# A change to a kernel

A Trainium2 kernel in Tile. Each change is traced through the code before it is run; then its result is given, and at the end why.

## The reference

~~~python
import numpy as np
import jax
import jax.numpy as jnp
def _softmax(x, axis=-1):
    return jax.nn.softmax(x, axis=axis)
def _gelu(x):
    return jax.nn.gelu(x, approximate=True)
def _silu(x):
    return jax.nn.silu(x)
def _sigmoid(x):
    return jax.nn.sigmoid(x)
def _layernorm(x, axis=-1, eps=1e-5):
    m = jnp.mean(x, axis=axis, keepdims=True)
    v = jnp.var(x, axis=axis, keepdims=True)
    return (x - m) / jnp.sqrt(v + eps)
def _scatter_add(tgt, idx, src, axis=0):
    return tgt.at[idx].add(src)
def _segment_sum(src, seg, n):
    return jax.ops.segment_sum(src, seg, n)
kernel_name = 'mk_adj_preln_d2_adj_256_83421f'
def setup_inputs(seed: int = 0):
    np.random.seed(seed)
    _w = jnp.asarray
    def _rec_inputs():
        import jax
        import jax.numpy as jnp
        _gk = jax.random.key(seed)
        x = -0.0005207 + 1.001 * jax.random.normal(jax.random.fold_in(_gk, 1), (8, 2048, 256), jnp.float32)
        _a = jax.random.bernoulli(jax.random.fold_in(_gk, 2), 0.015625, (2048, 2048))
        _a = jnp.logical_or(_a, jnp.swapaxes(_a, -1, -2))
        _a = jnp.logical_or(_a, jnp.eye(2048, dtype=bool))
        adj = _a.astype(jnp.int32)
        return x, adj
    x, adj = _rec_inputs()
    def _L0_gnn_setup():
        import jax, jax.numpy as jnp
        import numpy as np
        import math
        CHUNK = 256
        NUM_HEADS = 4
        EPS = 1e-05
        key = jax.random.key(seed)
        ks = jax.random.split(key, 12)
        B, N, F = (4, 2048, 256)
        x = jax.random.normal(ks[0], (B, N, F), dtype=jnp.float32)
        adj_matrix = jax.random.randint(ks[1], (N, N), 0, 2, dtype=jnp.int32)
        s = 1.0 / math.sqrt(F)
        Wq = jax.random.normal(ks[2], (F, F), dtype=jnp.float32) * s
        bq = jnp.zeros((F,), dtype=jnp.float32)
        Wk = jax.random.normal(ks[3], (F, F), dtype=jnp.float32) * s
        bk = jnp.zeros((F,), dtype=jnp.float32)
        Wv = jax.random.normal(ks[4], (F, F), dtype=jnp.float32) * s
        bv = jnp.zeros((F,), dtype=jnp.float32)
        Wo = jax.random.normal(ks[5], (F, F), dtype=jnp.float32) * s
        bo = jnp.zeros((F,), dtype=jnp.float32)
        gamma = jnp.ones((F,), dtype=jnp.float32)
        beta = jnp.zeros((F,), dtype=jnp.float32)
        return {'x': x, 'adj_matrix': adj_matrix, 'Wq': Wq, 'bq': bq, 'Wk': Wk, 'bk': bk, 'Wv': Wv, 'bv': bv, 'Wo': Wo, 'bo': bo, 'gamma': gamma, 'beta': beta}
    _L0_gnn_all = _L0_gnn_setup()
    _L0_gnn_in = {k: v for k, v in _L0_gnn_all.items() if k in ('Wq', 'bq', 'Wk', 'bk', 'Wv', 'bv', 'Wo', 'bo', 'gamma', 'beta', )}
    del _L0_gnn_all
    def _L1_gnn_setup():
        import jax, jax.numpy as jnp
        import numpy as np
        IN_DIM = 256
        OUT_DIM = 64
        NUM_HEADS = 4
        ALPHA = 0.2
        NEG_INF = -9000000000000000.0
        key = jax.random.key(seed)
        k1, k2, k3, k4 = jax.random.split(key, 4)
        B, N = (4, 2048)
        h = jax.random.normal(k1, (B, N, IN_DIM), dtype=jnp.float32)
        adj = jax.random.randint(k2, (N, N), 0, 2, dtype=jnp.int32)
        W = jax.random.normal(k3, (IN_DIM, NUM_HEADS * OUT_DIM), dtype=jnp.float32) * (1.0 / np.sqrt(IN_DIM))
        a = jax.random.normal(k4, (2 * OUT_DIM,), dtype=jnp.float32) * (1.0 / np.sqrt(2 * OUT_DIM))
        return {'h': h, 'adj': adj, 'W': W, 'a': a}
    _L1_gnn_all = _L1_gnn_setup()
    _L1_gnn_in = {k: v for k, v in _L1_gnn_all.items() if k in ('W', 'a', )}
    del _L1_gnn_all
    return {
        "x": x,
        "adj": adj,
        "L0_gnn_Wq": _L0_gnn_in["Wq"],
        "L0_gnn_bq": _L0_gnn_in["bq"],
        "L0_gnn_Wk": _L0_gnn_in["Wk"],
        "L0_gnn_bk": _L0_gnn_in["bk"],
        "L0_gnn_Wv": _L0_gnn_in["Wv"],
        "L0_gnn_bv": _L0_gnn_in["bv"],
        "L0_gnn_Wo": _L0_gnn_in["Wo"],
        "L0_gnn_bo": _L0_gnn_in["bo"],
        "L0_gnn_gamma": _L0_gnn_in["gamma"],
        "L0_gnn_beta": _L0_gnn_in["beta"],
        "L1_gnn_W": _L1_gnn_in["W"],
        "L1_gnn_a": _L1_gnn_in["a"],
    }
def reference(x, adj, L0_gnn_Wq, L0_gnn_bq, L0_gnn_Wk, L0_gnn_bk, L0_gnn_Wv, L0_gnn_bv, L0_gnn_Wo, L0_gnn_bo, L0_gnn_gamma, L0_gnn_beta, L1_gnn_W, L1_gnn_a):
    import jax
    import jax.numpy as jnp
    def _L0_gnn_ref(x, adj_matrix, Wq, bq, Wk, bk, Wv, bv, Wo, bo, gamma, beta):
        import jax, jax.numpy as jnp
        import numpy as np
        import math
        CHUNK = 256
        NUM_HEADS = 4
        EPS = 1e-05
        B, N, Fin = x.shape
        H = NUM_HEADS
        Dout = Wq.shape[0]
        Dh = Dout // H
        Nc = N // CHUNK
        q = (x @ Wq.T + bq).reshape(B, N, H, Dh).transpose(0, 2, 1, 3)
        k = (x @ Wk.T + bk).reshape(B, N, H, Dh).transpose(0, 2, 1, 3)
        v = (x @ Wv.T + bv).reshape(B, N, H, Dh).transpose(0, 2, 1, 3)
        kc = k.reshape(B, H, Nc, CHUNK, Dh)
        vc = v.reshape(B, H, Nc, CHUNK, Dh)
        scores = jnp.einsum('bhnd,bhjcd->bhnjc', q, kc) / jnp.sqrt(jnp.asarray(Dh, dtype=q.dtype))
        scores = jnp.clip(scores, -10.0, 10.0)
        mask = adj_matrix.reshape(N, Nc, CHUNK)[None, None]
        scores = jnp.where(mask == 0, jnp.asarray(-10.0, scores.dtype), scores)
        attn = jax.nn.softmax(scores, axis=-1)
        ctx = jnp.einsum('bhnjc,bhjcd->bhnd', attn, vc)
        ctx = ctx.transpose(0, 2, 1, 3).reshape(B, N, Dout)
        out = ctx @ Wo.T + bo
        out = out + x
        mu = jnp.mean(out, axis=-1, keepdims=True)
        var = jnp.mean(jnp.square(out - mu), axis=-1, keepdims=True)
        out = (out - mu) * jax.lax.rsqrt(var + EPS) * gamma + beta
        return out
    def _L1_gnn_ref(h, adj, W, a):
        import jax, jax.numpy as jnp
        import numpy as np
        IN_DIM = 256
        OUT_DIM = 64
        NUM_HEADS = 4
        ALPHA = 0.2
        NEG_INF = -9000000000000000.0
        B, N, _ = h.shape
        H, D = (NUM_HEADS, OUT_DIM)
        q = (h @ W).reshape(B, N, H, D)
        a_src, a_dst = (a[:D], a[D:])
        e_src = jnp.einsum('bnhd,d->bnh', q, a_src)
        e_dst = jnp.einsum('bnhd,d->bnh', q, a_dst)
        e = e_src[:, :, None, :] + e_dst[:, None, :, :]
        e = jnp.where(e >= 0, e, ALPHA * e)
        mask = (adj > 0)[None, :, :, None]
        e = jnp.where(mask, e, NEG_INF)
        attn = jax.nn.softmax(e, axis=2)
        h_prime = jnp.einsum('bijh,bjhd->bihd', attn, q)
        return jax.nn.elu(h_prime.reshape(B, N, H * D))
    h = jnp.maximum(_layernorm(x, axis=-1), 0.0)
    x = x + _L0_gnn_ref(h, adj, L0_gnn_Wq, L0_gnn_bq, L0_gnn_Wk, L0_gnn_bk, L0_gnn_Wv, L0_gnn_bv, L0_gnn_Wo, L0_gnn_bo, L0_gnn_gamma, L0_gnn_beta)
    h = jnp.maximum(_layernorm(x, axis=-1), 0.0)
    x = x + _L1_gnn_ref(h, adj, L1_gnn_W, L1_gnn_a)
    return x
_drawn_inputs = setup_inputs
def setup_inputs(seed=0):
    import zlib
    import numpy as np
    out = dict(_drawn_inputs(seed))
    spreads = {'L0_gnn_bq': (0.0, 0.8),
     'L0_gnn_bk': (0.0, 0.8),
     'L0_gnn_bv': (0.0, 0.1),
     'L0_gnn_bo': (0.0, 0.401),
     'L0_gnn_gamma': (1.0, 0.2),
     'L0_gnn_beta': (0.0, 0.1)}
    factors = {'L1_gnn_a': 4.396}
    for name, (base, spread) in spreads.items():
        noise = np.random.default_rng([zlib.crc32(name.encode()), seed]).standard_normal(out[name].shape)
        drawn = base * np.exp(spread * noise) if base else spread * noise
        out[name] = jnp.asarray(drawn.astype(out[name].dtype))
    for name, factor in factors.items():
        out[name] = (out[name] * factor).astype(out[name].dtype)
    return out
~~~

## The kernel

This version passes the check below. Parts that the changes do not touch are left out, as marked.

~~~python
from contextlib import ExitStack
import concourse.bass as bass
import concourse.tile as tile
from concourse import mybir
from concourse.masks import make_identity
from concourse._compat import with_exitstack
F32 = mybir.dt.float32
BF16 = mybir.dt.bfloat16
I32 = mybir.dt.int32
FP8 = mybir.dt.float8e5
AF = mybir.ActivationFunctionType
ALU = mybir.AluOpType
PSUM = bass.MemoryType.PSUM
P = 128
# ... lines 15 to 19 left out
def bcast(ap, axis, n):
    ap = ap.unsqueeze(axis)
    shape = list(ap.shape)
    shape[axis] = n
    return ap.broadcast_to(shape)
def mean_rstd(nc, small, mv, n, tag):
    rstd = small.tile([P, n], F32, tag=tag, name=tag)
    nc.vector.tensor_scalar(rstd, mv[:, :, 1], EPS, None, ALU.add)
    nc.scalar.activation(rstd, rstd, AF.Sqrt)
    nc.vector.reciprocal(rstd, rstd)
    return rstd
def row_stats(nc, small, mv, row):
    st = small.tile([P, 6], F32, tag="st", name="st")
    nc.vector.bn_stats(st, row)
    nc.vector.bn_aggr(mv, st)
@with_exitstack
def layers(
    ctx, tc, x, adj, Wq, bq, Wk, bk, Wv, bv, Wo, bo, gamma, beta, W, a, x1, out, ident, dram, verdict
):
    nc = tc.nc
    B, N, F = x.shape
    H = 4
    DH = F // H
    QB = 512
    HALF = 2 * QB
    NQB = N // QB
    NKT = N // P
    NCH = N // 256
    NT = QB // P
    FC = F // P
    const = ctx.enter_context(tc.tile_pool(name="const_l", bufs=1))
    big = ctx.enter_context(tc.tile_pool(name="big", bufs=2))
    small = ctx.enter_context(tc.tile_pool(name="small", bufs=2))
    ctx.enter_context(tc.manual_schedule())
    first_layer = ctx.enter_context(ExitStack())
    weights_of = first_layer.enter_context(tc.tile_pool(name="first_e", bufs=10))
    psum = first_layer.enter_context(tc.tile_pool(name="first_psum", bufs=1, space=PSUM))
    rest = []
    def pair(dtype=F32):
        n = QB if dtype == F32 else 2 * QB
        return psum.tile([P, 2, n], dtype, tag="big", name="big", bufs=3)
# ... lines 61 to 67 stand in the diff
        xb = big.tile([P, NT, F], F32, tag="x", name="x", bufs=3)
        queue.dma_start(xb, rows[blk * QB : (blk + 1) * QB, :].rearrange("(t p) f -> p t f", p=P))
        return xb
    def ahead(rows, queue):
        coming = load(rows, 0, queue)
        for blk in range(NQB):
            xb = coming
            if blk + 1 < NQB:
                coming = load(rows, blk + 1, queue)
            yield xb
    power = const.tile([P, 1], F32, tag="power", name="power")
    nc.vector.memset(power, -0.5)
    def norms():
        rstd = small.tile([P, NKT], F32, tag="rstd", name="rstd", bufs=3)
        off = small.tile([P, NKT], F32, tag="off", name="off", bufs=3)
        return rstd, off
    def roots(mv, rstd, off, of):
        nc.gpsimd.tensor_scalar(rstd[:, of], mv[:, of, 1], EPS, None, ALU.add)
        nc.gpsimd.tensor_tensor(rstd[:, of], rstd[:, of], power.broadcast_to([P, of.stop - of.start]), ALU.pow)
        nc.gpsimd.tensor_scalar(off[:, of], mv[:, of, 0], -1.0, None, ALU.mult)
        nc.gpsimd.tensor_tensor(off[:, of], off[:, of], rstd[:, of], ALU.mult)
    def normal(xb, blk, two, norm):
        rstd, off = norm
        hs = []
        for t in (2 * two, 2 * two + 1):
            n = blk * NT + t
            h = big.tile([P, F], F32, tag="h", name="h", bufs=3)
            nc.scalar.activation(
                h, xb[:, t, :], AF.Relu, scale=rstd[:, n : n + 1], bias=off[:, n : n + 1]
            )
            hs.append(h)
        return hs
    def narrow(to, lhsT, rhs, start, stop):
        for j in range(0, P, 32):
            nc.tensor.matmul(to[j : j + 32], lhsT[:, j : j + 32], rhs, start=start, stop=stop)
    def flip(to, tile):
        nc.tensor.transpose(to, tile, ident)
    def turn(hs, two, hT):
        ps = aux().rearrange("p (t c r) -> p c t r", t=2, c=FC)
        for u in range(2):
            for c in range(FC):
                flip(ps[:, c, u, :], hs[u][:, c * P : (c + 1) * P])
        nc.scalar.copy(
            hT[:, :, two * 256 : (two + 1) * 256].rearrange("p c (t r) -> p c t r", t=2), ps
        )
    def block_turned(xb, blk, norm, hT):
        hs = normal(xb, blk, 0, norm)
        yield True
        turn(hs, 0, hT)
        hs = normal(xb, blk, 1, norm)
        yield
        turn(hs, 1, hT)
        yield
    def sides(rhs, two, hT):
        ps = aux().rearrange("p (t f) -> p t f", t=2)
        for u in range(2):
            t = 2 * two + u
            for ic in range(FC):
                narrow(
                    ps[:, u, :],
                    hT[:, ic, t * P : (t + 1) * P],
# ... lines 129 to 133 left out
    aside = []
    quiet = []
    here = [-3]
    def later(k=1):
        n = here[0]
        while here[0] < n + k:
            yield False
# ... lines 141 to 148 left out
    def advance(all_of=True, mask_first=False):
        moved = all_of and tick()
        for steps_of in sorted(aside, key=lambda steps_of: mask_first and steps_of is not all_limits):
            got = next(steps_of, aside)
            if got is aside:
                aside.remove(steps_of)
            moved = moved or got is not False
            if got is None:
                if here[0] < 0:
                    aside.append(aside.pop(aside.index(steps_of)))
                break
        return moved
    def drain(until=lambda: False):
        while not until() and advance():
            pass
    limit = const.tile([P, NQB, NKT, QB], FP8, tag="limit", name="limit")
    below = const.tile([P, NQB, 2 * NT], I32, tag="below", name="below")
    made = []
    identb = const.tile([P, P], BF16, tag="identb", name="identb")
# ... lines 168 to 172 left out
    def limits():
        parts = [(qb, t, half) for qb in range(NQB) for t in range(NT) for half in range(2)]
        def fetch(k):
            qb, t, half = parts[k]
# ... lines 177 to 180 left out
        def cast(k):
            m = masks[:, k % 2, :]
            nc.scalar.copy(m, raws[k])
            qb, t, half = parts[k]
# ... lines 185 to 192 left out
        for k, (qb, t, half) in enumerate(parts):
# ... lines 194 to 213 left out
    def block(b, blk, xb, turned, qs, ks, vs):
        def due(*slots):
            return b == 0 or here[0] >= first_of(b) + slots[blk]
        while not due(*TURN):
            yield False
        hT = big.tile([P, FC, QB], F32, tag="hT", name="hT", bufs=1)
# ... lines 220 to 258 left out
    def batch(b):
        qkv[b] = ([], [], [])
        rstd, off = norm_of[b] = norms()
        mv = small.tile([P, NKT, 2], F32, tag="mv", name="mv", bufs=1)
        ready, turned = [], []
# ... lines 264 to 267 left out
        def statistics():
            for blk in range(NQB):
# ... lines 270 to 275 left out
                xb = load(x[b], blk)
# ... lines 277 to 284 left out
        for blk in range(NQB):
# ... lines 286 to 332 left out
        ps = aux()[:, :F]
# ... lines 334 to 339 left out
    def scores(qb, kt, hp, qs, ks):
        ps = pair()
# ... lines 342 to 350 left out
        e = weights_of.tile([P, 2, QB], F32, tag="E", name="E")
        nc.vector.scalar_tensor_tensor(
            e, ps, -0.5, bcast(limit[:, qb, kt, :], 1, 2), ALU.max, ALU.min
        )
        return e
    def exponential(e):
        nc.scalar.activation(e, e, AF.Exp, scale=0.25 * EDGE)
    def weigh(kt, part, es, vs, both, first):
        for h in range(H):
            mine = slice(h * DH + 32 * part, h * DH + 32 * part + 32)
            nc.tensor.matmul(
                both[part][32 * h : 32 * h + 32, :],
                vs[kt // NT][:, kt % NT, mine],
# ... lines 364 to 372 left out
    def divide(sums):
        s = big.tile([P, QB], F32, tag="s", name="s", bufs=1)
        nc.scalar.copy(s, sums)
        got = small.tile([P, 16], F32, tag="sum", name="sum")
        nc.sync.dma_start(got, s[0:P:32, :].rearrange("h (j i) -> h j i", i=16))
        return got
    def spread(got):
        nc.vector.reciprocal(got, got)
        held = dram.tile([H, QB], F32, tag="inv", name="inv", bufs=3)
        nc.sync.dma_start(held.rearrange("h (j i) -> (h j) i", i=16), got)
        r = big.tile([P, QB], F32, tag="r", name="r", bufs=1)
        for h in range(H):
            nc.sync.dma_start(r[32 * h : 32 * h + 32, :], held[h, :].partition_broadcast(32))
        return r
    def accumulate(acc, both, r, first):
        to = acc if first else heads_tile("c", "c")
        for part in range(2):
            nc.vector.tensor_tensor(to[:, part, :], both[part], r, ALU.mult)
        if not first:
            nc.gpsimd.tensor_tensor(acc, acc, to, ALU.add)
    def finish(b, qb, acc):
        rstd, off = norm_of[b]
        xb = load(x[b], qb)
        n = here[0]
        while here[0] < n + 1:
            yield False
        yield True
        o = big.tile([P, NT, F], F32, tag="o", name="o")
        for t in range(NT):
            i = qb * NT + t
            nc.scalar.activation(
                o[:, t, :], xb[:, t, :], AF.Relu, scale=rstd[:, i : i + 1], bias=off[:, i : i + 1]
            )
        nc.gpsimd.tensor_tensor(o, o, bcast(brow["o"], 1, NT), ALU.add)
        yield True
        while here[0] < n + 3:
            yield False
        mv = small.tile([P, NT, 2], F32, tag="mv2", name="mv2")
        for two in range(NT // 2):
            ps = aux().rearrange("p (t f) -> p t f", t=2)
            for u in range(2):
                t = 2 * two + u
                for part in range(2):
                    narrow(
                        ps[:, u, :],
                        acc[:, part, t * P : (t + 1) * P],
                        wT["o"][:, part, :],
                        start=(part == 0),
                        stop=(part == 1),
                    )
            mine = o[:, 2 * two : 2 * two + 2, :]
            nc.vector.tensor_tensor(mine, mine, ps, ALU.add)
        yield
        for t in range(NT):
            row_stats(nc, small, mv[:, t, :], o[:, t, :])
        rstd2 = small.tile([P, NT], F32, tag="rstd2", name="rstd2")
        off2 = small.tile([P, NT], F32, tag="off2", name="off2")
        roots(mv, rstd2, off2, slice(0, NT))
        yield from later()
        for t in range(NT):
            nc.scalar.activation(
                o[:, t, :], o[:, t, :], AF.Identity,
                scale=rstd2[:, t : t + 1], bias=off2[:, t : t + 1],
            )
        for k in range(3):
            if k == 1:
                xb = load(x[b], qb)
            yield from later()
            more = (bcast(brow["gamma"], 1, NT), bcast(brow["beta"], 1, NT), xb)[k]
            nc.gpsimd.tensor_tensor(o, o, more, ALU.add if k else ALU.mult)
        nc.gpsimd.dma_start(
            x1[b][qb * QB : (qb + 1) * QB, :].rearrange("(t p) f -> p t f", p=P), o
        )
# ... lines 446 to 456 stand in the diff
        a_sb = big.tile([P, 4, DH], F32, tag="h", name="a", bufs=3)[:, :2, :]
        nc.sync.dma_start(a_sb, a.rearrange("(s d) -> s d", s=2).partition_broadcast(P))
        yield True
        wa = const.tile([P, FC, 32], F32, tag="wa", name="wa")
        nc.gpsimd.memset(wa, 0.0)
        for ic in range(FC):
            for s in range(2):
                prod = big.tile([P, H, DH], F32, tag="h", name="prod", bufs=3)
                nc.gpsimd.tensor_tensor(
                    prod, w[:, ic, :].rearrange("p (h d) -> p h d", h=H), bcast(a_sb[:, s, :], 1, H), ALU.mult
                )
                yield from later(2)
                nc.vector.tensor_reduce(
                    wa[:, ic, H * s : H * s + H], prod, mybir.AxisListType.X, ALU.add
                )
        shared["w"], shared["wa"] = w, wa
    def sources(held, h, **place):
        es = []
        for half in range(2):
            e = big.tile([P, HALF], F32, name="es", **place)
            nc.sync.dma_start(
                e,
                held[h, 2 * half : 2 * half + 2, :, :]
                .rearrange("b c p -> (b c p)")
                .partition_broadcast(P),
# ... lines 482 to 501 stand in the diff
                    nc.tensor.matmul(
                        ps[32 * c : 32 * c + 32, :],
                        wa[:, ic, :],
                        hT[:, ic, c * P : (c + 1) * P],
                        start=(ic == 0),
                        stop=(ic == FC - 1),
                    )
            nc.scalar.copy(er[:, blk, :], ps)
            hTs.append(hT)
            yield
        ends = small.tile([P, 2], F32, tag="ends", name="ends")
        nc.vector.tensor_reduce(ends[:, 0:1], er, mybir.AxisListType.XY, ALU.max)
        nc.vector.tensor_reduce(ends[:, 1:2], er, mybir.AxisListType.XY, ALU.min)
        held = dram.tile([2 * H, NQB, NT, P], F32, tag=f"er{b}", name=f"er{b}")
        for c in range(NT):
# ... lines 517 to 529 stand in the diff
        nc.vector.tensor_reduce(top, each[:, 0, : 2 * H, :], mybir.AxisListType.X, ALU.max)
        nc.vector.tensor_reduce(low, each[:, 1, : 2 * H, :], mybir.AxisListType.X, ALU.min)
        off_s = small.tile([P, H], F32, tag="off_s", name="off_s")
        nc.scalar.activation(off_s, top[:, :H], AF.Copy, scale=-0.8)
        off_d = small.tile([P, H], F32, tag="off_d", name="off_d")
        nc.scalar.activation(off_d, top[:, H:], AF.Copy, scale=-1.0)
        nc.gpsimd.tensor_tensor(spans[:, b, :], top, low, ALU.subtract)
        nc.gpsimd.tensor_tensor(least[:, b, :], top[:, :H], low[:, H:], ALU.add)
        yield True
        ps = aux().rearrange("p (b k) -> p b k", k=P)
        for blk in range(NQB):
            flip(ps[:, blk, :], er[:, blk, :])
        ed = ps.rearrange("p b (c k) -> p (b c) k", k=32)[:, :, H : 2 * H]
        far = small.tile([P, NKT, H], F32, tag="far", name="far")
        nc.vector.scalar_tensor_tensor(far, ed, -0.8, bcast(off_s, 1, NKT), ALU.mult, ALU.add)
        logs = small.tile([P, NKT // 2, 2, H], F32, tag="logs", name="logs", bufs=1)
        nc.vector.tensor_tensor(
            logs.rearrange("p n s h -> p (n s) h"), ed, bcast(off_d, 1, NKT), ALU.add
        )
        yield
        quot = small.tile([P, NKT // 2, H], F32, tag="quot", name="quot")
        nc.gpsimd.tensor_tensor(quot, logs[:, :, 0, :], logs[:, :, 1, :], ALU.subtract)
        nc.scalar.activation(far, far, AF.Exp)
        share = small.tile([P, NKT // 2, 2, H], F32, tag="share", name="share")
        nc.scalar.activation(share, logs, AF.Exp)
        yield True
        nc.scalar.activation(quot, quot, AF.Exp)
        yield True
        if b == 0:
            following[0] = sources(held, 0, tag="q", bufs=4)
        while b == 0 and here[0] < (B - 1) * NQB * NCH + 3 * NCH + 4:
# ... lines 561 to 569 stand in the diff
                    q[:, 2 * two : 2 * two + 2, :].rearrange("p t (h d) -> p (t h) d", h=H),
                    ps.rearrange("p t (h d) -> p (t h) d", h=H),
                    bcast(flat[:, n : n + 2, :].rearrange("p t h -> p (t h)"), 2, DH),
                    ALU.mult,
# ... lines 574 to 581 stand in the diff
            yield False
        for two in range(NKT // 2):
            mine = limit[:, qb, 2 * two : 2 * two + 2, :]
            nc.scalar.activation(mine, mine, AF.Relu, scale=2.0 * FULL, saturate=False)
            yield True
    def last_batch():
        yield from batch(B - 1)
        yield from sources_of(W, a)
        yield from preparation(0)
    steps = [(b, qb, c) for b in range(B) for qb in range(NQB) for c in range(NCH)]
    aside += [first_batch, all_limits]
    for _ in range(6):
        advance()
    aside.append(bias())
    accs = {}
    def prepared(step):
        b, qb, c = step
        drain(lambda: qb in made and b in qkv and len(qkv[b][1]) > c // 2 and len(qkv[b][0]) > qb)
        qs, ks, _ = qkv[b]
        tiles = [[scores(qb, 2 * c + k, hp, qs, ks) for hp in range(2)] for k in range(2)]
        for e in tiles[0]:
            exponential(e)
        yield tiles
        for e in tiles[1]:
            exponential(e)
        added = []
        for hp in range(2):
            both = heads_tile("add", "add")
            nc.gpsimd.tensor_tensor(both, tiles[0][hp], tiles[1][hp], ALU.add)
            added.append(both)
        yield added
    weights = {}
    for n in range(-2, len(steps)):
        here[0] = n
        if n >= 0:
            b, qb, c = steps[n]
            if n == 0:
                aside.sort(key=lambda steps_of: steps_of is all_limits)
            b1 = 1 if n == 1 else b + 2 if (qb, c) == (NQB - 1, NCH - 2) else B
            if b1 < B:
                aside.append(batch(b1) if b1 + 1 < B else last_batch())
            if b == B - 1 and c == NCH - 2:
                aside.append(fill(qb))
            drain(lambda: len(qkv[b][2]) > c // 2)
            both = banks("both")
            def contexts(k):
                for part in range(2):
                    weigh(2 * c + k, part, weights[n][0][k], qkv[b][2], both, k == 0)
            contexts(0)
        if n < NQB * NCH or qb == NQB - 1 or qb == 0 and c < NCH // 2:
            advance(n < 0)
        coming = prepared(steps[n + 2]) if n + 2 < len(steps) else iter(())
        weights[n + 2] = [next(coming, None)]
        inside = -1 <= n < len(steps) - 1
        if inside:
            sums = pair()[:, 0, :]
            add_up(weights[n + 1][1], sums)
            got = divide(sums)
        weights[n + 2].append(next(coming, None))
        if n >= 0:
            contexts(1)
            if c == 0:
                accs[qb] = heads_tile("acc", "acc")
            accumulate(accs[qb], both, r, c == 0)
            weights.pop(n)
            if c == NCH - 1:
                quiet.append(finish(b, qb, accs[qb]))
        if inside:
            r = spread(got)
        advance(mask_first=0 <= n < NCH)
    inverse_most = const.tile([P, 4 * B], F32, tag="most", name="most")
    def nears(near, es, h, off_s):
        for half in range(2):
            nc.scalar.activation(
# ... lines 656 to 668 stand in the diff
            own = slice(h * DH + 32 * part, h * DH + 32 * part + 32)
            for blk in range(NQB):
                nc.tensor.matmul(
                    acc[part][32 * blk : 32 * blk + 32, :],
                    qn[jt // NT][:, jt % NT, own],
                    e[:, blk, :],
                    start=(jt == 0),
                    stop=(jt == NKT - 1),
                )
    def add_up_rows(jt, blocks, for_sums, den, first, last):
        for blk in range(NQB):
            nc.tensor.matmul(
                den[32 * blk : 32 * blk + 32, :],
                for_sums[:, jt, :],
                blocks[blk],
# ... lines 684 to 762 stand in the diff
        weigh_rows(jt, h, now, qn, acc)
        m = jt // 2
# ... lines 765 to 777 stand in the diff
                    ts[half], ts[half], now[:, 2 * half : 2 * half + 2, :], ALU.add
                )
            due.append((s + LAG, jt, [ts[blk // 2][:, blk % 2, :] for blk in range(NQB)]))
        if jt == NKT - 1:
# ... lines 782 to 799 stand in the diff
    nc.vector.tensor_reduce(worst[:, 0:1], spans, mybir.AxisListType.XY, ALU.max)
    nc.vector.tensor_reduce(worst[:, 1:2], least, mybir.AxisListType.XY, ALU.min)
    nc.vector.tensor_reduce(worst[:, 2:3], inverse_most, mybir.AxisListType.X, ALU.max)
    lowest = small.tile([P, 1], I32, tag="lowest", name="lowest", bufs=1)
    nc.vector.tensor_reduce(lowest, below, mybir.AxisListType.XY, ALU.min)
    nc.vector.tensor_copy(worst[:, 3:4], lowest)
    for k, (bound, op) in enumerate(
        ((60.0, ALU.is_gt), (-12.0, ALU.is_lt), (1e26, ALU.is_gt), (0.0, ALU.is_lt))
    ):
        nc.vector.tensor_scalar(bad[:, k : k + 1], worst[:, k : k + 1], bound, None, op)
    ps = aux()
    nc.tensor.matmul(ps[:1, :4], ones[:, 0:1], bad, start=True, stop=True)
    total = small.tile([1, 1], F32, tag="total", name="total", bufs=1)
    nc.vector.tensor_reduce(total, ps[:1, :4], mybir.AxisListType.X, ALU.add)
    nc.vector.tensor_scalar(verdict, total, 0.0, None, ALU.is_gt)
@with_exitstack
def gat_layer(ctx, tc, x1, adj, W, a, out, ident):
    nc = tc.nc
    B, N, F = out.shape
    H = 4
    D = F // H
    BLK = 512
    NB = N // BLK
    NT = BLK // P
    NI = N // P
    FC = F // P
    const = ctx.enter_context(tc.tile_pool(name="a_const", bufs=1))
    rows = ctx.enter_context(tc.tile_pool(name="a_rows", bufs=5))
    wide = ctx.enter_context(tc.tile_pool(name="a_wide", bufs=3))
    work = ctx.enter_context(tc.tile_pool(name="a_work", bufs=2))
    small = ctx.enter_context(tc.tile_pool(name="a_small", bufs=4))
# ... lines 831 to 833 left out
    def load_x(b, blk):
        xb = rows.tile([P, NT, F], F32, tag="x", name="x")
        nc.sync.dma_start(
            xb, x1[b][blk * BLK : (blk + 1) * BLK, :].rearrange("(t p) f -> p t f", p=P)
        )
        return xb
    first = [load_x(0, blk) for blk in range(NB)]
    w_sb = const.tile([P, FC, F], F32, tag="w", name="w")
    nc.sync.dma_start(w_sb, W.rearrange("(c p) f -> p c f", p=P))
    a_src = const.tile([P, 2], F32, tag="a_src", name="a_src")
    nc.vector.memset(a_src, 0.0)
    a_col = const.tile([P, 1], F32, tag="a_col", name="a_col")
    for hh in range(2):
        own = slice(hh * D, (hh + 1) * D)
        nc.sync.dma_start(a_src[own, hh : hh + 1], a[:D].unsqueeze(1))
        nc.sync.dma_start(a_col[own, :], a[D:].unsqueeze(1))
    a_dst = const.tile([P, P], F32, tag="a_dst", name="a_dst")
    nc.vector.tensor_copy(a_dst, a_col.broadcast_to([P, P]))
    mask = []
    for i in range(NI):
        raw = wide.tile([P, N], I32, tag="wide", name="adj_in")
        nc.sync.dma_start(raw, adj[i * P : (i + 1) * P, :])
        m = const.tile([P, N], BF16, tag=f"mask{i}", name=f"mask{i}")
        nc.vector.tensor_scalar(m, raw, 0.0, GONE, ALU.is_le, ALU.mult)
        mask.append(m)
    def pj():
        return ps_pj.tile([P, 1024], F32, tag="pj", name="pj")
    def project(xb):
        mv = small.tile([P, NT, 2], F32, tag="mv", name="mv", bufs=2)
        for t in range(NT):
            row_stats(nc, small, mv[:, t, :], xb[:, t, :])
        rstd = mean_rstd(nc, small, mv, NT, "rstd")
        ps = pj().rearrange("p (c f) -> p c f", c=2)
        for t in range(NT):
            h = work.tile([P, F], F32, tag="h", name="h")
            nc.vector.tensor_scalar(h, xb[:, t, :], mv[:, t, 0:1], 0.0, ALU.subtract, ALU.max)
            nc.scalar.activation(h, h, AF.Copy, scale=rstd[:, t : t + 1])
# ... lines 871 to 874 left out
        hT = work.tile([P, FC, BLK], F32, tag="hT", name="hT", bufs=1)
        nc.scalar.copy(hT, ps)
        ps = pj().rearrange("p (t f) -> p t f", t=NT)
        for t in range(NT):
            for ic in range(FC):
                nc.tensor.matmul(
                    ps[:, t, :],
                    hT[:, ic, t * P : (t + 1) * P],
# ... lines 883 to 886 left out
        qn = rows.tile([P, NT, F], F32, tag="qn", name="qn", bufs=7)
        nc.vector.tensor_copy(qn, ps)
        ps = pj().rearrange("p (c f) -> p c f", c=2)
        for oc in range(FC):
            for ic in range(FC):
                nc.tensor.matmul(
                    ps[:, oc, :],
                    w_sb[:, ic, oc * P : (oc + 1) * P],
                    hT[:, ic, :],
# ... lines 896 to 900 left out
        ps = pj()[:, : NT * H].rearrange("p (t h) -> p t h", h=H)
# ... lines 902 to 917 left out
        for two in range(NB // 2):
# ... lines 919 to 943 left out
    def exponentials(e, top):
        den = small.tile([P, 1], F32, tag="den", name="den")
        nc.scalar.activation(e, e, AF.Exp, bias=top, accum_out=den)
        return den
    def turn(e):
        eT = []
        for half in range(2):
            ps = ps_big.tile([P, 8, P], F32, tag="eT", name="eT_ps")
            for k in range(8):
                j = half * 8 + k
                nc.tensor.transpose(ps[:, k, :], e[:, j * P : (j + 1) * P], ident)
            t = wide.tile([P, 8, P], F32, tag="eT", name="eT")
            nc.scalar.copy(t, ps)
            eT.append(t)
        return eT
    def weigh(h, eT, blocks):
        ps = ps_o.tile([P, D], F32, tag="o", name="o_ps")
# ... lines 961 to 969 left out
    def finish(b, h, i, ps, den, blocks):
# ... lines 971 to 979 left out
        xb = blocks[i // NT][0]
        mine = xb[:, i % NT, h * D : (h + 1) * D]
# ... lines 982 to 990 left out
    for b in range(B):
        eds = {0: destinations(0, blocks)}
        e, top = attend(*steps[0], *eds[0], blocks)
        den = exponentials(e, top)
        weighed = None
        following = []
        for n, (h, i) in enumerate(steps):
# ... lines 998 to 1010 left out
            e, den = e1, den1
# ... lines 1012 to 1020 left out
):
    nc = tc.nc
    B, N, F = x.shape
    const = ctx.enter_context(tc.tile_pool(name="const", bufs=1))
    dram = ctx.enter_context(tc.tile_pool(name="dram", bufs=1, space=bass.MemoryType.DRAM))
    ident = const.tile([P, P], F32, tag="ident", name="ident")
    make_identity(nc, ident)
    x1 = [dram.tile([N, F], F32, tag=f"x1_{b}", name=f"x1_{b}") for b in range(B)]
# ... lines 1029 to 1039 left out
def kernel(**inputs):
# ... lines 1041 to 1047 left out
    for name in _INS:
        v = _np.ascontiguousarray(inputs[name])
        arrays[f"in_{name}_dram"] = v
        args.append(
            nc.dram_tensor(
# ... lines 1053 to 1055 left out
    for i, (shape, dtype) in enumerate(_OUTS):
        dt = _mybir.dt.from_np(_np.dtype(dtype))
        args.append(nc.dram_tensor(f"out_{i}_dram", shape, dt, kind="ExternalOutput").ap())
# ... lines 1059 to 1063 left out
~~~

## The check

Each version is built for the chip and then run in the instruction-level simulator with its race detector on. The run must end, and the outputs must be finite and agree with the reference within bounds. A version can fail by a data race, a semaphore race, a deadlock, NaN or inf, wrong values, a read of memory that it has not written, or a refusal by the build. The simulator fills memory that was never written with NaN and refuses most reads of bytes that still belong to an earlier tile. Tile gives a tile its slot at its first write; tiles of one tag take their slots in the order in which the code first writes them, while other ready work may be reordered; a deadlock over slots is found when the kernel is built. The race detector takes semaphore waits and drains, with what follows from them, as order. Queue order serves between TensorE's matmuls and transposes, except in the row-tile case below; on another engine it does not order a compute instruction's write after an earlier compute instruction's read, whatever the distance. It also counts as data races, when nothing orders them, two engines on one PSUM bank and 32-partition quadrant, reads included; two matmuls from different row tiles of one tiling mode into one bank and quadrant; and two Pool instructions in which different Q7 cores both read or both write the same 16 partitions, the cores being counted from each operand's start partition. A wait on an engine's compute instruction covers its earlier compute instructions. Most reads of SBUF or PSUM bytes last written under another tensor's name are refused, padding included.

## Change 1, to the kernel above

~~~diff
--- before.py
+++ after.py
@@ -61,7 +61,7 @@
     def banks(name):
         return [psum.tile([P, QB], F32, tag=f"both{k}", name=name) for k in range(2)]
     def aux(dtype=F32):
-        return rest[0][:, 1, :] if rest else pair(dtype)[:, 0, :]
+        return rest[0] if rest else pair(dtype)[:, 0, :]
     def heads_tile(name, tag, bufs=2):
         return big.tile([P, 2, QB], F32, tag=tag, name=name, bufs=bufs)
     def load(rows, blk, queue=nc.sync):
@@ -446,11 +446,15 @@
         yield from later()
         for t in range(NT):
             row_stats(nc, small, moments[:, b, qb * NT + t, :], o[:, t, :])
+        yield from later()
+        roots(moments[:, b], *norm_at(b), slice(qb * NT, (qb + 1) * NT))
         yield True
     shared, following, near = {}, {}, []
     moments = const.tile([P, B, NKT, 2], F32, tag="moments", name="moments")
     least = const.tile([P, B, H], F32, tag="least", name="least")
     spans = const.tile([P, B, 2 * H], F32, tag="spans", name="spans")
+    def norm_at(b):
+        return moments[:, b, :, 1], moments[:, b, :, 0]
     def sources_of(W, a):
         w = const.tile([P, FC, F], F32, tag="wq", name="w")
         nc.sync.dma_start(w, W.rearrange("(c p) f -> p c f", p=P))
@@ -482,20 +486,38 @@
             )
             es.append(e)
         return es
+    at = [0]
+    EVEN = (26, 28, 36, 42, 50, 52, 58, 60), (82, 87, 92, 97, 102, 108, 113, 119)
+    PACE = {
+        0: EVEN,
+        1: ((1, 3, 9, 11, 17, 19, 25, 27), [40 + 3 * i for i in range(8)]),
+        2: ((45, 48, 51, 54, 57, 60, 63, 66), EVEN[1]),
+    }
     def preparation(b):
         w, wa = shared["w"], shared["wa"]
-        rstd, off = norms()
-        roots(moments[:, b], rstd, off, slice(0, NKT))
-        norm = rstd, off
-        yield True
+        TURNS, SIDES = PACE.get(b, EVEN)
+        def pace(n):
+            while b and at[0] < max(b - 2, 0) * H * NKT + n:
+                yield False
+        norm = norm_at(b)
         er = const.tile([P, NQB, P], F32, tag="wv", name="er")
         hTs = []
         for blk, xb in enumerate(ahead(x1[b], nc.sync if b else nc.gpsimd)):
             if blk == 0:
-                yield from later(0 if b else 2)
+                if b == 0:
+                    yield from later(2)
                 yield True
             hT = big.tile([P, FC, QB], F32, tag="kv", name="hT1", bufs=12)
-            yield from block_turned(xb, blk, norm, hT)
+            if b == 0:
+                yield from block_turned(xb, blk, norm, hT)
+            for two in range(NT // 2 if b else 0):
+                yield from pace(TURNS[2 * blk + two] - 2)
+                hs = normal(xb, blk, two, norm)
+                yield two == 0
+                yield from pace(TURNS[2 * blk + two])
+                turn(hs, two, hT)
+                yield
+            yield from pace(TURNS[2 * blk + 1] + 2)
             ps = aux()[:, :P]
             for ic in range(FC):
                 for c in range(NT):
@@ -517,13 +539,14 @@
             nc.sync.dma_start(held[:, :, c, :], er[32 * c : 32 * c + 2 * H, :, :])
         bounds = dram.tile([P, 2], F32, tag=f"ends{b}", name=f"ends{b}")
         nc.sync.dma_start(bounds, ends)
-        yield from later()
+        yield from pace(TURNS[-1] + 6) if b else later()
         gm = big.tile([P, P, 2], F32, tag="h", name="gm", bufs=3)
         nc.sync.dma_start(
             gm.rearrange("p k s -> p (k s)"), bounds.rearrange("k s -> (k s)").partition_broadcast(P)
         )
         for _ in range(3):
             yield True
+        yield from pace(TURNS[-1] + 10)
         top = small.tile([P, 2 * H], F32, tag="top", name="top")
         low = small.tile([P, 2 * H], F32, tag="bottom", name="bottom")
         each = gm.rearrange("p (c k) s -> p s k c", k=32)
@@ -561,9 +584,11 @@
             yield False
         qn = []
         flat = share.rearrange("p n s h -> p (n s) h")
+        shared[b] = qn, held, off_s, far, quot, flat
         for blk in range(NQB):
             q = big.tile([P, NT, F], F32, tag="kv", name="qn", bufs=12)
             for two in range(2):
+                yield from pace(SIDES[2 * blk + two])
                 ps = sides(w, two, hTs[blk])
                 n = blk * NT + 2 * two
                 nc.vector.tensor_tensor(
@@ -574,8 +599,6 @@
                 )
                 if two == 1:
                     qn.append(q)
-                if blk == NQB - 1 and two == 1:
-                    shared[b] = qn, held, off_s, far, quot, flat
                 yield
     def fill(qb):
         while here[0] < (B - 1) * NQB * NCH + qb * NCH + NCH - 1:
@@ -656,13 +679,11 @@
                 near[:, 2 * half : 2 * half + 2, :].rearrange("p b q -> p (b q)"),
                 es[half], AF.Exp, scale=0.8, bias=off_s[:, h : h + 1],
             )
-    def clipped(jt, h, near, far, edge):
+    def clipped(jt, h, near, far):
         e = second_e.tile([P, NQB, QB], F32, tag="e", name="e")
-        for of in (slice(0, 2), slice(2, 4)) if edge else (slice(0, 4),):
-            nc.vector.scalar_tensor_tensor(
-                e[:, of, :], near[:, of, :], far[:, jt, h : h + 1], limit[:, of, jt, :],
-                ALU.max, ALU.min,
-            )
+        nc.vector.scalar_tensor_tensor(
+            e, near, far[:, jt, h : h + 1], limit[:, :, jt, :], ALU.max, ALU.min
+        )
         return e
     def weigh_rows(jt, h, e, qn, acc):
         for part in range(2):
@@ -684,79 +705,112 @@
                 start=first,
                 stop=last,
             )
-    def column(to, h):
-        return to[:, h * DH : (h + 1) * DH].rearrange("(n p) d -> p n d", p=P)
+    dens = const.tile([P, 2, 32], F32, tag="identb", name="dens")
+    nc.gpsimd.memset(dens, 1.0)
+    def columns(rows, to, h):
+        for blk in range(NQB):
+            yield (
+                rows[32 * blk : 32 * blk + 32, :, :],
+                to[blk * QB : (blk + 1) * QB, h * DH : (h + 1) * DH].rearrange("(j r) d -> r j d", r=32),
+            )
+    ENDS = (13, 13, 18, 20, 22, 23)
     def ending(k, cT, dT):
         b, h = passes[k]
+        def due(n):
+            while k + 1 < len(passes) and at[0] < (k + 1) * NKT + n:
+                yield False
+        for blk in range(NQB):
+            nc.sync.dma_start(
+                dens[32 * blk : 32 * blk + NKT, 0, :],
+                dT[32 * blk : 32 * blk + 1, :].rearrange("o (j r) -> o j r", r=32),
+            )
+        yield True
+        yield from due(ENDS[0])
+        nc.vector.transpose(dens[:, 1, :], dens[:, 0, :])
+        r = dens[:, 1, :NKT]
+        nc.vector.reciprocal(r, r)
+        nc.vector.tensor_reduce(inverse_most[:, k : k + 1], r, mybir.AxisListType.X, ALU.max)
+        yield from due(ENDS[1])
+        z = big.tile([P, NKT, 2, 32], F32, tag="c", name="z")
+        for part in range(2):
+            nc.vector.transpose(
+                z[:, :, part, :], cT[:, part, :].rearrange("p (j r) -> p j r", r=32)
+            )
+        yield True
         xs = big.tile([P, NKT, DH], F32, tag="acc", name="xh")
-        nc.sync.dma_start(xs, column(x1[b], h))
-        yield True
-        ps = aux().rearrange("p (c k) -> p c k", c=NT)
-        for c in range(NT):
-            flip(ps[:, c, :], dT[:, c * P : (c + 1) * P])
-        r = small.tile([P, NT, NQB], F32, tag="inverse", name="inverse")
-        nc.vector.reciprocal(r, ps.rearrange("p c (b k) -> p c b k", k=32)[:, :, :, 0])
-        nc.vector.tensor_reduce(
-            inverse_most[:, k : k + 1], r.rearrange("p c b -> p (c b)"), mybir.AxisListType.X, ALU.max
-        )
-        yield
-        z = big.tile([P, NQB, NT, DH], F32, tag="c", name="z")
-        for part in range(2):
-            ps = aux().rearrange("p (t f) -> p t f", t=NT)
-            for t in range(NT):
-                flip(ps[:, t, :], cT[:, part, t * P : (t + 1) * P])
-            nc.vector.tensor_tensor(
-                z[:, :, :, 32 * part : 32 * part + 32].rearrange("p b t d -> p t b d"),
-                ps.rearrange("p t (b d) -> p t b d", d=32),
-                bcast(r, 3, 32),
-                ALU.mult,
-            )
-            yield
-        low = big.tile([P, NQB, NT, DH], F32, tag="c", name="low")
+        for mine, theirs in columns(xs, x1[b], h):
+            nc.sync.dma_start(mine, theirs)
+        low = big.tile([P, NKT, DH], F32, tag="c", name="low")
+        parts = []
         for half in range(2):
-            of = slice(2 * half, 2 * half + 2)
-            xh = xs[:, half * (NKT // 2) : (half + 1) * (NKT // 2), :].rearrange("p n d -> p (n d)")
-            zh, lh = (i[:, of, :, :].rearrange("p b t d -> p (b t d)") for i in (z, low))
+            of = slice(half * (NKT // 2), (half + 1) * (NKT // 2))
+            xh, lh = (i[:, of, :].rearrange("p n d -> p (n d)") for i in (xs, low))
+            zh = z[:, of, :, :].rearrange("p n s d -> p (n s d)")
+            parts.append((xh, zh, lh))
+            yield from due(ENDS[2 + half])
+            for n in range(of.start, of.stop):
+                nc.scalar.activation(z[:, n, :, :], z[:, n, :, :], AF.Copy, scale=r[:, n : n + 1])
             nc.scalar.activation(lh, zh, AF.Relu, scale=-1.0)
             nc.scalar.activation(lh, lh, AF.Exp, scale=-1.0)
             nc.scalar.activation(zh, zh, AF.Relu)
             nc.scalar.activation(xh, xh, AF.Copy, bias=-1.0)
             yield True
+        for half, (xh, zh, lh) in enumerate(parts):
+            yield from due(ENDS[4 + half])
             nc.gpsimd.tensor_tensor(zh, zh, lh, ALU.add)
             nc.gpsimd.tensor_tensor(xh, xh, zh, ALU.add)
             yield True
-        nc.sync.dma_start(column(out[b], h), xs)
+        for mine, theirs in columns(xs, out[b], h):
+            nc.sync.dma_start(theirs, mine)
     LAG = 2
     SINGLE = (3, NKT // 2 - 1)
     first_layer.close()
     second_e = ctx.enter_context(tc.tile_pool(name="second_e", bufs=5))
     psum = ctx.enter_context(tc.tile_pool(name="second_psum", bufs=1, space=PSUM))
     near = psum.tile([P, NQB, QB], F32, tag="near", name="near")
-    rest.append(psum.tile([P, 2, QB], F32, tag="rest", name="rest"))
+    rest.append(psum.tile([P, QB], F32, tag="rest", name="rest"))
+    den = psum.tile([P, QB], F32, tag="den", name="den")
     passes = [(b, h) for b in range(B) for h in range(H)]
     rounds = [(k, jt) for k in range(len(passes)) for jt in range(NKT)]
-    drain(lambda: 0 in shared)
+    drain(lambda: 0 in shared and len(shared[0][0]) == NQB)
     def begun(k, jt):
         b, h = passes[k]
         if jt == 0:
             nears(near, following.pop(k), h, shared[b][2])
-        return clipped(jt, h, near, shared[b][3], jt in (0, NKT - 1))
+        return clipped(jt, h, near, shared[b][3])
+    def scaled(k, jt, e):
+        b, h = passes[k]
+        ts = []
+        for half in range(2):
+            t = heads_tile("t", "q", 4)
+            nc.scalar.activation(
+                t, e[:, 2 * half : 2 * half + 2, :], AF.Copy,
+                scale=shared[b][4][:, jt // 2, h : h + 1],
+            )
+            ts.append(t)
+        return ts
     ready = [begun(*rounds[0]), begun(*rounds[1])]
-    due, ts, acc, den, before = [], None, None, None, None
+    due, acc = [], None
+    ts = scaled(0, 0, ready[0])
     for s, (k, jt) in enumerate(rounds):
         here[0] = len(steps) + s // 4
+        at[0] = s
         b, h = passes[k]
         qn, held, off_s, far, quot, share = shared[b]
         if s + 2 < len(rounds):
             ready.append(begun(*rounds[s + 2]))
         now = ready.pop(0)
-        if jt == 0:
-            acc = banks("acc1")
+        if jt == 1:
             for_sums = big.tile([P, NKT, 32], F32, tag="sr"[k % 2], name="for_sums", bufs=1)
             nc.scalar.copy(for_sums, bcast(share[:, :, h], 2, 32))
-            if h == 0 and b + 1 < B:
-                aside.append(preparation(b + 1))
-        if jt == (2 if k % 4 < 3 else 8) and k + 1 < len(passes):
+        if jt == 0:
+            drain(lambda: len(qn) == NQB)
+            acc = banks("acc1")
+            if k == 0:
+                aside.append(preparation(1))
+        if (k, jt) == (2, 6) or jt == 6 and h == 1 and 0 < b < B - 2:
+            aside.append(preparation(b + 2))
+        if jt == 2 and k + 1 < len(passes):
             b1, h1 = passes[k + 1]
             drain(lambda: b1 in shared)
             following[k + 1] = sources(shared[b1][1], h1, tag="add")
@@ -765,13 +819,8 @@
         if m in SINGLE:
             due.append((s, jt, [now[:, blk, :] for blk in range(NQB)]))
         elif jt % 2 == 0:
-            ts = []
-            for half in range(2):
-                t = heads_tile("t", "q", 4)
-                nc.scalar.activation(
-                    t, now[:, 2 * half : 2 * half + 2, :], AF.Copy, scale=quot[:, m, h : h + 1]
-                )
-                ts.append(t)
+            if jt:
+                ts = scaled(k, jt, now)
         else:
             for half in range(2):
                 nc.gpsimd.tensor_tensor(
@@ -782,18 +831,17 @@
             cT = big.tile([P, 2, QB], F32, tag="hT", name="cT", bufs=1)
             for part in range(2):
                 nc.scalar.copy(cT[:, part, :], acc[part])
+            if k + 1 < len(passes):
+                ts = scaled(k + 1, 0, ready[0])
         for entry in [entry for entry in due if entry[0] <= s]:
             due.remove(entry)
             _, j, blocks = entry
-            if j == 1:
-                den = rest[0][:, 0, :]
             add_up_rows(j, blocks, for_sums, den, j == 1, j == NKT - 1)
         if jt == NKT - 1:
             dT = const.tile([P, QB], F32, tag="wk", name="dT")
             nc.scalar.copy(dT, den)
             aside.insert(0, ending(k, cT, dT))
-        if jt != NKT - 3:
-            advance()
+        advance()
     drain()
     bad = small.tile([P, 4], F32, tag="bad", name="bad", bufs=1)
     worst = small.tile([P, 4], F32, tag="worst", name="worst", bufs=1)
~~~

### Trace

1. The hunks in order:
   - `aux` returns `rest[0]`.
   - `finish` gains `later()` and an in-place `roots` on `moments`. `norm_at` is new.
   - `preparation` is paced by `at[0]` and `PACE`. `shared[b]` is published before `qn` is full, and `pace` waits stand before gm and `top`.
   - `clipped` is one instruction.
   - `dens` is new, under const tag `identb`.
   - `ending` uses vector transposes, z in tag `c`, xs in tag `acc`, and 32-row DMAs.
   - PSUM: `rest` has one bank and `den` its own.
   - Loop: `scaled` for the next pass at jt 15, `for_sums` at jt 1, preparations appended two batches ahead, and an `advance()` every round.

2. PSUM space. near is 4×2 KiB, rest 1 bank, den 1 bank, both0 and both1 2 banks: 8 banks in all. Every `aux` user needs at most 512 fp32: turn 2·2·128, sides 2·256, the er flips 4·128. All fit one bank.

3. In-place roots. rstd is `moments[:, b, :, 1]` and off is column 0. Pool writes var+EPS over var, raises it to the power, negates the mean in place, then multiplies by rstd. No original value is needed afterwards. `row_stats` on VectorE writes those entries first and Tile orders the pair. Each slice is treated once, by its own `finish`. All Pool operands start at partition 0.

4. Does anyone read a batch's norm before its last `finish`? preparation(0) runs behind `batch(B - 1)`, long after batch 0. finish(7,3) is still running at round 0, but preparation(7) is paced from 5·64+24. Closed.

5. `dens` is [P,2,32] fp32, 256 B, the size of a [P,128] bf16 `identb`. Pool memsets all of it. The DMA fills partitions 32blk..32blk+15 of column 0 from dT, 1·16·32 elements on both sides. The passing `got` DMA likewise relies on equal counts, [4,32,16] into [128,16]. The other 16 partitions hold 1.0, so no NaN enters the transpose. The last readers of `identb` lie in left-out lines; mask building must end before the last scores of the first layer, which precede this tile.

6. Index check. dens[32blk+j,0,r]=den(blk, 32j+r), so the 32×32 transpose gives dens[32blk+r,1,j]. z[32blk+r,j,part,d] comes from cT[32blk+d,part,32j+r]. `columns` maps partition 32blk+r, index j to row blk·512+32j+r. All three agree, and QB/32 = 16 = NKT. Both transposes go SBUF to SBUF with dims divisible by 32. The Trainium skill's "VectorE: DVE Perf Modes" gives VectorE exactly independent 32×32 blocks. How the builder takes the three-dimensional stepped output is not printed.

7. Ending lifetimes. Ending k is inserted at s=16k+15 and issues its dT reads in that round. It transposes dens and cT at 16(k+1)+13. The next cT is written at 16(k+1)+15, so one slot serves. r is last used at +20, which is 16(k+2)+4, and dens is transposed again at 16(k+2)+13. z, low and xs finish near 16(k+2)+7, before the next z. Endings stand at the front of `aside`, so a None from a preparation does not delay them.

8. The `q` tag has 4 slots. `sources(held, 0)` takes two, read by the first `nears`. `scaled(0,0)` takes the other two. m=1 comes at jt 2; m=2 at jt 4 follows the sums of m=0 at jt 3. At jt 15 the next pass's ts is written while m=6 still awaits its sums; m=5 was freed at jt 13, so a pair is free. ready[0] is then round s+1, the next pass's jt 0. Index 4 of shared is quot.

9. den and for_sums. The first sum (j=1) is due at jt 3 and for_sums is written at jt 1. m=6 is due at jt 15, and m=7 is immediate. Nothing crosses a pass, so the start flag precedes every accumulation.

10. Is `qn` full by its drain? preparation(1): the last side is at 61, needed at 64. preparation(2), appended at 38: last at 119, needed at 128. preparation(3), appended at 86 with base 64: last at 183, needed at 192. B=8, so b=1..5 append 3..7. `b1 in shared` is asked at 50, 114, 178; publication follows rounds 37, 76 and 134 by a few steps. An unsatisfied drain would stop quietly, but none is reached late.

11. Do 12 `kv` slots suffice? Worst case, s=114: qn of batch 1 has 4 (its block 0 is freed at 115), preparation(2) has 4 qn and one hT, preparation(3) has 3 hT. Total 12. At 122: 2+4+4=10. At 52: 3+5+2=10. The fit is exact and no write waits on a later reader. A one-round delay of preparation(3) only eases it; block 2 of preparation(2) is freed at 108, six rounds earlier.

12. Other tags shared by overlapping preparations. er (one slot): preparation(1) flips shortly after 37 and preparation(2) writes at 50; preparation(2) flips after 76 and preparation(3) writes at 94. h: gm of preparation(2) runs from 72 to about 76 and preparation(3) starts at 88. off_s, far, quot and share (two slots): preparation(2) writes after 76, past batch 0's end at 63; preparation(3) after 134, past 127. x: two in `ahead` plus one in finish(7,3) make three.

13. Bank sharing. den no longer shares a tile with aux. The copies and matmuls on rest, den and both are ordered by Tile, and no matmul changes row tile. Single-form `clipped` spans four banks, as the non-edge form did.

14. Weighing. The riskiest new accesses are the `kv` allocation at s=114, closed by the count of exactly 12, and the stepped VectorE transpose into z, closed by the block mapping but not by a printed builder rule. No certain fault emerged; the forecast is a pass, with some doubt left on the transpose form and the tight slot count.

Verdict before the run: it passes the check (chance of passing: 77 in 100).

### Result

The version produced NaN or inf.

~~~text
output 0 (8, 2048, 256): relative error nan (under 2e-2 is asked for); farthest at (7, 0, 128): nan for -0.08115796744823456; 131072 of 4194304 elements are not finite
~~~

## Trying a fix

The 131072 bad elements are 2048 rows of 64 columns, and (7, 0, 128) puts them in batch 7, head 2: the whole output of pass 30. Its `ending` waits in `due` for `at[0]` to reach 31·16+18 = 514, but the last round sets 511. The closing `drain()` finishes ending 31, sees only `False` from ending 30 and stops, so that store is never issued and `out` stays NaN. The new waits set this off; the guard exempts only pass 31. Raising `at[0]` after the loop would not suffice: ending 31, in front, would rewrite `dens[:, 1, :]` before ending 30 scales by it. The repair must finish ending 30 before ending 31 while keeping it behind ending 29. A cap in `due` does so. The last `pace` wait, 320+119 = 439, is reached.

~~~diff
--- before.py
+++ after.py
@@ -718,5 +718,5 @@
         b, h = passes[k]
         def due(n):
-            while k + 1 < len(passes) and at[0] < (k + 1) * NKT + n:
+            while k + 1 < len(passes) and at[0] < min((k + 1) * NKT + n, len(rounds) - NKT // 2):
                 yield False
         for blk in range(NQB):
~~~

The cap is 504 and changes pass 30 alone, since pass 29 waits at most for 503. Ending 30 transposes at 504, scales at 505 and 506, adds at 507 and 508 and stores at 509, before ending 31 exists. Ending 29 last reads its `r` at 500 and issues its last use of tag `c` at 503, so `dens` and both slots are free in program order. The remaining risk is a second fault that the NaN hid. Chance of passing: 90 in 100.

The patched version passed the check.

The run confirms that the store of pass 30 is now issued and that the NaN hid no other fault that the check reports; the patched version was not run on a chip. The patch cures the fault. It gives up the paced starts of pass 30 alone: waits of 509 to 519 become 504, and its steps then follow one per round. The other passes keep their pacing.

## Why change 1 failed

The rule comes from the code: a generator that yields `False` counts as no progress, and `drain()` stops once a sweep of `advance()` moves nothing, even with generators left in `aside`. A wait on a counter must therefore open at a value that the counter reaches, or be lifted, as the guard lifts it for pass 31. Before the change `ending` had no such wait; each of its yields was `True` or `None`, so the closing `drain()` ran every ending to its store. A chip would be harmed too, because `layers` then contains no store to that slice.

The trace in hindsight. Step 7 went wrong: "r is last used at +20, which is 16(k+2)+4" and "z, low and xs finish near 16(k+2)+7". It used a general k and assumed that the round always comes. Putting in k=30 gives 516 and 519, beyond any round of the loop.

Step 10 stated the needed fact, "An unsatisfied drain would stop quietly", but applied it only to `qn` and `shared`, not to generators left in `aside`. Step 14 then placed the risk in the `kv` slots and the transpose form, neither of which the message concerns; the patched version passes with both unchanged.

To carry over. When a change gates deferred generators on a loop counter, evaluate each threshold for the last items against the counter's final value, and check whether the closing drain can leave a generator suspended with its output store not issued.
